# Graph-attention gating over sorted edges feeding a four-expert mixture layer

A Trainium2 kernel in raw Bass, and a series of changes to it. Each change is traced through the code, then its result is given.

`prepare` turns each edge into a word and a destination class in `hi_all` and `low_all`, and `rank` gives each edge its place by one-hot matmuls. In `rank` the vector engine writes one-hots group by group, four columns at a time, into `hot` and into `gone`, a ring of 16 rows; the tensor engine multiplies them, and the scalar engine supplies `steps` and copies counts. `pool_rows` scatters the edge words by place, `segment_max` and `segment_sum` walk the sorted chunks with a run-time trip count, and `route` and `combine` form the gates and weigh the expert outputs. Edges whose source is `TOKENS - 1` or above share one table row, so they are only counted, in `b.many`, and enter `sums` as its starting value. Explicit semaphores order the engines: the increments that are waited for ride on the producing instruction or DMA, and each engine waits for a count in its own stream.

## The inputs

The reference program's inputs, by name, type and shape:

~~~text
x: float32 [4, 64, 64, 256]
L0_ffn_W_gat: float32 [256, 16]
L0_ffn_att_src: float32 [4, 4]
L0_ffn_att_dst: float32 [4, 4]
L0_ffn_b_gat: float32 [16]
L0_ffn_ln_gamma: float32 [16]
L0_ffn_ln_beta: float32 [16]
L0_ffn_W1: float32 [4, 256, 512]
L0_ffn_b1: float32 [4, 512]
L0_ffn_W2: float32 [4, 512, 256]
L0_ffn_b2: float32 [4, 256]
L0_ffn_edge_index: int32 [2, 1048576]
~~~

## The kernel

This version passes the check below. Parts that the changes do not touch are left out, as marked.

~~~python
import numpy as np
import concourse.bass as bass
from concourse import mybir
F32 = mybir.dt.float32
BF16 = mybir.dt.bfloat16
I32 = mybir.dt.int32
ALU = mybir.AluOpType
ACT = mybir.ActivationFunctionType
AX = mybir.AxisListType
P = 128
IMAGES, SIDE, D = 4, 64, 256
M = SIDE * SIDE
TOKENS = IMAGES * M
TILES = TOKENS // P
PAIRS = TILES // 2
PAIRS_OF_IMAGE = M // P // 2
DC = D // P
BANK = 512
CORR_CHUNKS = M // BANK
EXPERTS, HEADS, HID = 4, 4, 512
HC = HID // P
GAT = HEADS * EXPERTS
TAB = HEADS + GAT + HEADS
LN_C_EPS, LN_T_EPS, LN_G_EPS = 1e-6, 1e-5, 1e-5
EDGES = 1048576
ECOLS = EDGES // P
ECHUNK = 512
EQ = 4
CHUNK = EQ * P
MAX_CHUNKS = EDGES // CHUNK + TILES
CHUNK_COLS = (MAX_CHUNKS + 8 + P - 1) // P
MOST_PAIRS = (MAX_CHUNKS + 3) // 4 * 2
CAPACITY = CHUNK_COLS * P * CHUNK
SENTINEL = 255
BIG = float(2 ** 21)
MASKED = -1.0e30
SUPER = P
GROUPS = SUPER // 4
SCAT = 128
SCAT_SEMS = 8
SUM_SLOTS = 4
RING_GROUPS, LAG = 4, 2
HI_AT = 7 * M + M // 2
LOW_AT = HI_AT + (ECOLS + SUPER) // 2
C_IDENT, C_RANK, C_ONES, C_IOTA = 0, P, 2 * P, 3 * P
C_DIAG = 5 * P
C_FOLD = C_DIAG + 64
C_CID = C_FOLD + 16
C_WINDOW = C_CID + CHUNK_COLS
C_BEFORE = C_WINDOW + 2 * P - 1
C_PICK = C_BEFORE + 3 * GROUPS
C_LIFT = C_PICK + GROUPS
C_ALL = C_LIFT + 1
C_NET = C_ALL
WIRES = P
HALF = WIRES // 2
UNIT_GROUPS = 4
SLOTS = 2
# ... lines 59 to 76 left out
GROUP_STAGES = group_stages()
TICKS = len(GROUP_STAGES) + 1
BLOCK_TICKS = [t for t, (p, k) in enumerate(GROUP_STAGES) if t > 0 and 2 * p <= HALF]
# ... lines 80 to 97 left out
C_TOTAL = C_NET + TICKS * WIRES
# ... lines 99 to 125 left out
STAGES = sort_stages()
N_STAGES = len(STAGES)
N_CARRIED = sum(k < p for p, k in STAGES)
# ... lines 129 to 147 left out
RUNS = rank_runs()
class Tally:
    def __init__(self, engine, sem, base=0):
        self.engine, self.sem, self.base, self.n = engine, sem, base, 0
    def mark(self, instruction):
        self.n += 1
        return instruction.then_inc(self.sem, 1)
    def wait(self):
        self.engine.wait_ge(self.sem, self.base + self.n)
    def then(self, instruction):
        self.mark(instruction)
        self.wait()
class Buffers:
    pass
def build(nc, x, w_gat, att_src, att_dst, b_gat, ln_gamma, ln_beta, w1, b1, w2, b2, edges, consts, out):
    sb = nc.alloc_sbuf_tensor
    sem = nc.alloc_semaphore
    def scratch(name, shape, dt=F32):
        return nc.dram_tensor(name, shape, dt, kind="Internal").ap()
# ... lines 167 to 198 left out
    psum = nc.alloc_psum_tensor("psum", [P, 8, BANK], F32)
# ... lines 200 to 202 left out
    def carve(first, shape, dt=F32):
        n = int(np.prod(shape))
        width = n if dt in (F32, I32) else n // 2
        v = arena[:, first:first + width]
        if dt is not F32:
            v = v.bitcast(dt)
        if len(shape) == 2:
            return v.rearrange("p (a b) -> p a b", a=shape[0])
        if len(shape) == 3:
            return v.rearrange("p (a b c) -> p a b c", a=shape[0], b=shape[1])
        return v
# ... lines 214 to 238 left out
def prepare(nc, b):
# ... lines 240 to 282 left out
    N_E = ECOLS // ECHUNK // 2
    SUBS = ECHUNK // 64
    N_X = TILES // 8
    with nc.Block() as block:
        @block.sync
        def _(sp):
            sp.dma_start(b.cst[:], b.consts[:, 0:C_ALL]).then_inc(const_in, 16)
            sp.dma_start(b.net[:].rearrange("p t w -> p (t w)"), b.consts[:, C_NET:]).then_inc(const_in, 16)
            for n, v in enumerate((b.att_src.rearrange("h e -> (h e)"), b.att_dst.rearrange("h e -> (h e)"), b.b_gat,
                                   b.ln_gamma, b.ln_beta)):
                sp.dma_start(b.gat[:, n, :], v.rearrange("(o k) -> o k", o=1).broadcast_to([P, GAT])).then_inc(
                    const_in, 16)
            sp.dma_start(b.wtab[:, :, HEADS:HEADS + GAT], b.w_gat.rearrange("(c p) n -> p c n", p=P)).then_inc(
                const_in, 16)
            with sp.Fori(0, N_E) as i:
                for s in range(2):
                    sp.wait_ge(edges_read, (i * 2 + s) if s == 0 else i * 2)
                    col = (i * 2 + s) * ECHUNK
                    sp.dma_start(src_in[:, s, :], edges_v[0, :, bass.ds(col, ECHUNK)]).then_inc(edge_in[s], 16)
                    sp.dma_start(dst_in[:, s, :], edges_v[1, :, bass.ds(col, ECHUNK)]).then_inc(edge_in[s], 16)
            for e in range(EXPERTS):
                with nc.allow_non_contiguous_dma("biases by hidden unit"):
                    sp.dma_start(b.b1s[:, e, :], b.b1[e].rearrange("(m p) -> p m", p=P)).then_inc(weight_in, 16)
            sp.dma_start(b.b2s[:], b.b2[:, :]).then_inc(weight_in, 16)
            for s in range(2):
                sp.dma_start(xs[s], x_q[s]).then_inc(x_in[s], 16)
            with sp.Fori(0, N_X) as i:
                for s in range(2):
                    sp.wait_ge(turned_copied, i * 2 + s + 1)
                    tok = (i * 2 + s) * 512
                    sp.dma_start(b.xnt_d[:, :, bass.ds(tok, 512)], xt[s]).then_inc(xt_out[s], 16)
                    sp.dma_start(b.hk_d[:, :, bass.ds(tok, 512)], ht[s]).then_inc(xt_out[s], 16)
                    nxt = ((i * 2 + s + 2) % (TILES // 4))
                    sp.dma_start(xs[s], x_q[bass.ds(nxt, 1)].rearrange("o p q d -> (o p) q d")).then_inc(x_in[s], 16)
            sp.wait_ge(fill_out, 64)
            sp.wait_ge(weight_in, 16 * (EXPERTS + 1))
            for s in range(2):
                sp.wait_ge(xt_out[s], 32 * N_X)
                sp.wait_ge(word_out[s], 16 * N_E)
                sp.wait_ge(x_in[s], 16 * (N_X + 1))
        @block.vector
        def _(dve):
# ... lines 325 to 342 left out
                                                   tmp[:].rearrange("p (h e) -> p h e", h=HEADS), AX.X, ALU.add))
            base = t.n
            STEPS = 5
            with dve.Fori(0, N_E) as i:
                for s in range(2):
                    k = i * 2 + s
                    t = Tally(dve, dve_step, base=k * STEPS + base)
                    dve.wait_ge(edge_in[s], (i + 1) * 32)
                    dve.wait_ge(word_out[s], i * 16)
                    dst, src = dst_in[:, s, :], src_in[:, s, :]
                    nc.vector.tensor_scalar(lo7, dst, P - 1, None, ALU.bitwise_and)
                    nc.vector.tensor_scalar(hi, dst, 7, None, ALU.logical_shift_right)
                    t.then(nc.vector.tensor_scalar(words[:, s, :], src, float(TOKENS - 1), 256.0, ALU.min, ALU.mult))
                    nc.vector.tensor_scalar(low_all[:, bass.ds(k * ECHUNK, ECHUNK)], lo7, 1.0, None, ALU.add)
                    nc.vector.tensor_scalar(beyond, hi, float(TILES), 8.0 * TILES, ALU.is_ge, ALU.mult)
                    t.then(nc.vector.tensor_scalar(code, src, float(TOKENS - 1), float(TILES), ALU.is_ge, ALU.mult))
                    t.then(nc.vector.tensor_tensor(code, code, hi, ALU.bitwise_or))
                    nc.vector.tensor_tensor(words[:, s, :], words[:, s, :], lo7, ALU.bitwise_or).then_inc(words_made, 1)
                    t.then(nc.vector.tensor_tensor(code, code, beyond, ALU.bitwise_or))
                    nc.vector.tensor_scalar(hi4, code, 3, None, ALU.logical_shift_right)
                    nc.vector.tensor_scalar(hi_all[:, bass.ds(k * ECHUNK, ECHUNK)], code, 512.0, None, ALU.min)
                    t.then(nc.vector.tensor_scalar(lo3, code, 7, None, ALU.bitwise_and))
                    for u in range(SUBS):
                        h = u % 2
                        dve.wait_ge(hot_used, k * SUBS + max(u - 1, 0))
                        cols = slice(u * 64, u * 64 + 64)
                        nc.vector.tensor_tensor(hot16[h], hi4[:, cols].unsqueeze(2).broadcast_to([P, 64, 16]),
                                                b.iota[:, 0:16].unsqueeze(1).broadcast_to([P, 64, 16]), ALU.is_equal)
                        nc.vector.tensor_tensor(hot8[h], lo3[:, cols].unsqueeze(2).broadcast_to([P, 64, 8]),
                                                     b.iota[:, 0:8].unsqueeze(1).broadcast_to([P, 64, 8]),
                                                     ALU.is_equal).then_inc(hot_ready, 1)
                    dve.wait_ge(hot_used, (k + 1) * SUBS)
# ... lines 375 to 378 left out
            X_STEPS = 7
# ... lines 380 to 400 left out
        def _(pe):
            pe.wait_ge(consts_cast, 1)
            with pe.Fori(0, 2 * N_E) as k:
                pe.wait_ge(edges_read, k)
                for u in range(SUBS):
                    pe.wait_ge(hot_ready, k * SUBS + u + 1)
                    l16 = hot16[u % 2].rearrange("p j b -> p (j b)")
                    l8 = hot8[u % 2].rearrange("p j b -> p (j b)")
                    for g in range(8):
                        last = nc.tensor.matmul(psum[:, 0, 0:64], l16[:, g * 128:g * 128 + 128],
                                                l8[:, g * 64:g * 64 + 64], start=(u == 0 and g == 0),
                                                stop=(u == SUBS - 1 and g == 7))
                    last.then_inc(hot_used, 1)
            with pe.Fori(0, N_X) as i:
                for s in range(2):
                    k = i * 2 + s
                    pe.wait_ge(normed, k + 1)
                    pe.wait_ge(turned_copied, k)
                    for c in range(DC):
                        for q in range(4):
                            nc.tensor.transpose(psum[:, xt_bank[s][c], q * P:q * P + P],
                                                xn[s][:, q, c * P:c * P + P], b.ident)
                            last = nc.tensor.matmul(psum[:, ht_bank[s][c], q * P:q * P + P],
                                                    xn[s][:, q, c * P:c * P + P], b.net[:, 0, :], start=True,
                                                    stop=True)
                    last.then_inc(turned, 1)
        @block.scalar
        def _(act):
            act.wait_ge(fill_ready, 1)
            fr = b.sorted_d.rearrange("(a p k) o -> a p (k o)", a=4, p=P)
            for a in range(4):
                act.dma_start(fr[a], fill).then_inc(fill_out, 16)
            with act.Fori(0, N_E) as i:
                for s in range(2):
                    k = i * 2 + s
                    act.wait_ge(words_made, k + 1)
                    act.dma_start(b.words_d[:, bass.ds(k * ECHUNK, ECHUNK)], words[:, s, :]).then_inc(word_out[s], 16)
            with act.Fori(0, N_X) as i:
                for s in range(2):
                    k = i * 2 + s
                    act.wait_ge(stats_ready, k + 1)
                    nc.scalar.activation(std[:, s, :], var, ACT.Sqrt).then_inc(std_ready, 1)
                    act.wait_ge(turned, k + 1)
                    act.wait_ge(xt_out[s], i * 32)
                    for c in range(DC):
                        nc.scalar.activation(xt[s][:, c, :], psum[:, xt_bank[s][c], :], ACT.Copy)
                        last = nc.scalar.activation(ht[s][:, c, :], psum[:, ht_bank[s][c], :], ACT.Copy)
                    last.then_inc(turned_copied, 1)
def rank(nc, b):
    sem, carve, psum = b.sem, b.carve, b.psum
    RING = 4 * RING_GROUPS
    PAIR_OF_HOTS = 2 * SUPER * P
# ... lines 453 to 495 left out
    SUPERS = ECOLS // SUPER
# ... lines 497 to 502 left out
    with nc.Block() as block:
        @block.vector
        def _(dve):
# ... lines 506 to 518 left out
            t.then(nc.vector.tensor_tensor(starts, ends, chunks, ALU.subtract))
            nc.vector.tensor_scalar(carry[:, 0, :], starts, float(CHUNK), None, ALU.mult).then_inc(base_ready, 1)
            t.then(nc.vector.tensor_scalar(loops_f[:, 1:2], ends[:, P - 1:P], float(SUM_SLOTS - 1), float(SUM_SLOTS),
                                           ALU.add, ALU.max))
# ... lines 523 to 529 left out
            t.then(nc.vector.tensor_reduce(tile_f, before, AX.X, ALU.add))
            nc.vector.tensor_scalar(tile_i, tile_f, float(TILES - 1), None, ALU.min).then_inc(small_made, 1)
            def one_hot(slot, n, super_):
                for j in range(4 * n, 4 * n + 4):
                    tile = hi_all[:, bass.ds(super_ * SUPER + j, 1)]
                    if slot == 0 and j == 0:
                        nc.vector.tensor_scalar(hot[slot][:, j, :], b.iota_bf[:, 0, :], tile, None, ALU.is_equal)
                        last = nc.vector.tensor_scalar(gone[:, (j - 1) % RING, :], b.iota_bf[:, 1, :], tile, None, ALU.is_equal)
                    else:
                        last = nc.vector.tensor_scalar(hot_pair(slot, j), b.iota_bf[:], tile, None, ALU.is_equal)
                last.then_inc(hot_ready, 1)
            def add_gone(k):
                dve.wait_ge(gone_used, (k + 1) * GROUPS)
                t = Tally(dve, gone_step, base=k * 3)
                sums, first, second = sums_of
                t.then(nc.vector.tensor_copy(sums[:, 0:P], psum[:, 5, 0:P]))
                t.then(nc.vector.tensor_tensor(first, sums[:, 0:P + 1], sums[:, 1:P + 2], ALU.subtract))
                t.then(nc.vector.tensor_tensor(second, first[:, 0:P], first[:, 1:P + 1], ALU.subtract))
                nc.vector.tensor_tensor(b.many[:], b.many[:], second, ALU.add).then_inc(many_ready, 1)
            for n in range(GROUPS):
                if n >= RING_GROUPS:
                    dve.wait_ge(gone_used, n - RING_GROUPS + 1)
                one_hot(0, n, 0)
            dve.wait_ge(gone_used, GROUPS + 1 - RING_GROUPS)
            with dve.Fori(0, SUPERS // 2) as i:
                for s in range(2):
                    k = i * 2 + s
                    dve.wait_ge(base_sum_ready, k + 1)
                    t = Tally(dve, digit_step, base=k * 5)
                    t.then(nc.vector.tensor_copy(base_i[0:3 * GROUPS, :], psum[0:3 * GROUPS, 6, 0:P]))
                    for d in range(3):
                        r = slice(d * GROUPS, (d + 1) * GROUPS)
                        t.then(nc.vector.tensor_scalar(digit_i[r, :], base_i[r, :], 8 * d, 255,
                                                       ALU.logical_shift_right, ALU.bitwise_and))
                    t.mark(nc.vector.tensor_copy(digits[0:3 * GROUPS, s, :], digit_i[0:3 * GROUPS, :]))
                    for g in range(GROUPS):
                        one_hot(1 - s, g, k + 1)
                        dve.wait_ge(gone_used, (k + 1) * GROUPS + g + 2 - RING_GROUPS)
                        dve.sem_inc(b.settled[0], 1)
                        dve.wait_ge(rank_ready, k * GROUPS + g + 1)
                        nc.vector.tensor_reduce(places[:, bass.ds(k * SUPER + g * 4, 4)],
                                                psum[:, g % 4, :].rearrange("p (q c) -> p q c", c=P), AX.X,
                                                ALU.max).then_inc(rank_used, 1)
                        if g == 1:
                            add_gone(k)
            dve.wait_ge(rank_used, SUPERS * GROUPS)
            for n in range(4):
                v = places[:, n * quarter:(n + 1) * quarter]
                t.then(nc.vector.tensor_scalar(over, v, BIG, 2.0 * BIG, ALU.is_lt, ALU.mult))
                if n >= 2:
                    dve.wait_ge(place_out[n % 2], 16)
# ... lines 581 to 586 left out
        def _(pe):
# ... lines 588 to 590 left out
            pe.wait_ge(base_ready, 1)
            def count(slot, g, bank):
                for j in range(4 * g, 4 * g + 4):
                    last = nc.tensor.matmul(psum[:, bank, 0:P], window[:, P - 1 - j:2 * P - 1 - j], hot[slot][:, j, :],
                                            start=(j == 0), stop=(j == SUPER - 1))
                return last
            def gone_by_token(super_, g, first=False):
                n = super_ * GROUPS + g
                pe.wait_ge(step_ready, n + 1)
                if g == 0 and not first:
                    pe.wait_ge(gone_step, super_ * 3 - 2)
                for j in range(4 * g, 4 * g + 4):
                    last = nc.tensor.matmul(psum[:, 5, 0:P], gone[:, (j - 1) % RING, :], steps[:, j % RING, :],
                                            start=(j == 0), stop=(j == SUPER - 1))
                last.then_inc(gone_used, 1)
            def bases(k, s):
                pe.wait_ge(count_copied, k + 1)
                pe.wait_ge(carry_ready, k)
                nc.tensor.matmul(psum[0:3 * GROUPS, 6, 0:P], lies_before, count_bf, start=True, stop=False)
                nc.tensor.matmul(psum[0:3 * GROUPS, 6, 0:P], b.ones[0:1, 0:3 * GROUPS], carry[0:1, s, :], start=False,
                                 stop=True).then_inc(base_sum_ready, 1)
                nc.tensor.matmul(psum[0:1, 7, 0:P], b.ones_bf[:, 0:1], count_bf, start=True, stop=False)
                nc.tensor.matmul(psum[0:1, 7, 0:P], b.ones[0:1, 0:1], carry[0:1, s, :], start=False,
                                 stop=True).then_inc(carry_sum_ready, 1)
            def ranks(k, s, first):
# ... lines 616 to 651 left out
            pe.wait_ge(many_ready, SUPERS)
            nc.tensor.transpose(psum[:, 5, 0:P], b.many[:], b.ident).then_inc(many_turned, 1)
        @block.scalar
        def _(act):
            def steps_of(super_, s):
                if not isinstance(super_, int):
                    act.wait_ge(step_ready, super_ * GROUPS)
                nc.scalar.activation(low_s[s], low_all[:, bass.ds(super_ * SUPER, SUPER)], ACT.Copy).then_inc(
                    low_copied, 1)
                act.wait_ge(low_copied, super_ + 1)
                for g in range(GROUPS):
                    n = super_ * GROUPS + g
                    if not (isinstance(n, int) and n < RING_GROUPS):
                        act.wait_ge(gone_used, n - (RING_GROUPS - 1))
                    for j in range(4 * g, 4 * g + 4):
                        last = nc.scalar.activation(steps[:, j % RING, :], b.iota, ACT.Relu,
                                                    bias=low_s[s][:, j:j + 1], scale=-1.0)
                    last.then_inc(step_ready, 1)
            steps_of(0, 0)
            with act.Fori(0, SUPERS // 2) as i:
                for s in range(2):
                    k = i * 2 + s
                    act.wait_ge(count_ready, k + 1)
                    act.wait_ge(carry_sum_ready, k)
                    nc.scalar.activation(count_bf, psum[:, 4, 0:P], ACT.Copy).then_inc(count_copied, 1)
                    act.wait_ge(carry_sum_ready, k + 1)
                    nc.scalar.activation(carry[0:1, 1 - s, :], psum[0:1, 7, 0:P], ACT.Copy).then_inc(carry_ready, 1)
                    steps_of(k + 1, 1 - s)
        @block.sync
        def _(sp):
            sp.wait_ge(small_made, 1)
            with nc.allow_non_contiguous_dma("a few words"):
                sp.dma_start(b.chunk_tile_d.rearrange("q p -> p q"), tile_i).then_inc(small_out, 16)
            sp.dma_start(b.loops_d[:, :], loops_i[0:1, :]).then_inc(small_out, 16)
            for n in range(4):
                sp.wait_ge(place_made, n + 1)
                sp.dma_start(b.place_d[:, n * quarter:(n + 1) * quarter], place_i[:, n % 2, :]).then_inc(
                    place_out[n % 2], 16)
            sp.wait_ge(small_out, 32)
            for s in range(2):
                sp.wait_ge(place_out[s], 32)
def pool_rows(nc, b):
# ... lines 694 to 732 left out
    def of(view, i):
        return view[bass.ds(i, 1)].rearrange("o p g d -> (o p) g d")
    PICK_AT, ADD_AT, DEV_AT, NORM_AT = 0, 4, 7, 8
    TURN_AT, TAB_AT, EXPERT_AT = 10, 11, 14
    STEPS = 8
    UNITS = M // WIRES // UNIT_GROUPS
    ROUNDS = UNITS // SLOTS
    PER_PAIR = ROUNDS * TICKS
    LAST_FIRST = (ROUNDS - 1) * TICKS + 1
    FRONT_STEPS = N_STAGES - 2
# ... lines 743 to 745 left out
    with nc.Block() as block:
        @block.sync
        def _(sp):
            def load_rows(i):
                sp.dma_start(rows[:], b.xnt_d[:, :, bass.ds(i * (2 * P), 2 * P)]).then_inc(rows_in, 16)
            def first_stages_done(i):
                for s in range(SLOTS):
                    sp.wait_ge(fe_ready[s], i * PER_PAIR + LAST_FIRST)
# ... lines 754 to 896 left out
        def _(dve):
# ... lines 898 to 919 left out
            def sort(i, after_first):
# ... lines 921 to 923 left out
                for s, (p, k) in enumerate(STAGES):
                    for g in range(2):
# ... lines 926 to 936 left out
                        nc.vector.tensor_tensor(hi_out, hi_in, lo_in, ALU.max)
                        nc.vector.tensor_tensor(lo_out, hi_in, lo_in, ALU.min).then_inc(sorted_[g], 1)
                    n_carried += k < p
                    if after_first and s == ADD_AT:
# ... lines 941 to 1051 left out
        @block.gpsimd
        def _(pool):
            per_sem = SCAT // SCAT_SEMS
            with pool.Fori(0, ECOLS // SCAT // 2) as i:
                for s in range(2):
                    for k in range(SCAT_SEMS):
                        pool.wait_ge(scattered[k], i * (2 * per_sem * 16) + (s * per_sem * 16 if s else 0))
                    pool.sem_inc(b.settled[1], 1)
                    col = (i * 2 + s) * SCAT
                    pool.dma_start(word_s[:, s, :], b.words_d[:, bass.ds(col, SCAT)]).then_inc(pool_in[s], 16)
                    pool.dma_start(place_s[:, s, :], b.place_d[:, bass.ds(col, SCAT)]).then_inc(pool_in[s], 16)
                    pool.wait_ge(pool_in[s], (i + 1) * 32)
                    pool.sem_inc(b.settled[1], 1)
                    for j in range(SCAT):
                        pool.indirect_dma_start(
                            out=b.sorted_d[:, :], out_offset=bass.IndirectOffsetOnAxis(ap=place_s[:, s, j:j + 1], axis=0),
                            in_=word_s[:, s, j:j + 1], in_offset=None, bounds_check=CAPACITY - 1,
                            oob_is_err=False).then_inc(scattered[j % SCAT_SEMS], 16)
            for k in range(SCAT_SEMS):
                pool.wait_ge(scattered[k], ECOLS // SCAT_SEMS * 16)
def newton(nc, t, r, tmp, v, std):
    t.then(nc.vector.reciprocal(r, std))
# ... lines 1074 to 1077 left out
def segment_max(nc, b):
# ... lines 1079 to 1102 left out
    def chunk(view, c):
        return view[bass.ds(c, 1)].rearrange("o p q -> (o p) q")
    with nc.Block() as block:
        @block.sync
        def _(sp):
            sp.dma_start(tiles_i[0:1, :], b.chunk_tile_d.rearrange("q p -> (q p)").rearrange("(o k) -> o k", o=1)
                         ).then_inc(setup_in, 16)
            sp.dma_start(loops_i[0:1, :], b.loops_d[:, :]).then_inc(setup_in, 16)
            sp.dma_start(table, b.table_d.rearrange("(t p) f -> p t f", p=P)).then_inc(setup_in, 16)
            sp.dma_start(b.last_row[:], b.table_d[TOKENS - 1:TOKENS, :].broadcast_to([P, TAB])).then_inc(setup_in, 16)
            for s in range(2):
                sp.dma_start(word[s], sorted_c[s]).then_inc(word_in[s], 16)
            sp.wait_ge(setup_in, 64)
            pairs = sp.value_load(loops_i[0:1, 0:1], min_val=1, max_val=MOST_PAIRS)
            with sp.Fori(0, pairs) as i:
                for s in range(2):
                    sp.wait_ge(source_ready, i * 2 + (s + 1))
                    sp.dma_start(word[s], chunk(sorted_c, i * 2 + (s + 2))).then_inc(word_in[s], 16)
                for s in range(2):
                    for q in range(EQ):
                        sp.wait_ge(got_in[s][q], (i + 1) * 16)
                    sp.dma_start(chunk(b.gathered_d, i * 2 + s), got[s].rearrange("p q f -> p (q f)")).then_inc(
                        store_out[s], 16)
            for s in range(2):
                sp.wait_ge(word_in[s], (pairs + 1) * 16)
                sp.sem_inc(b.settled[2], 1)
                sp.wait_ge(store_out[s], pairs * 16)
                sp.sem_inc(b.settled[2], 1)
        @block.vector
        def _(dve):
            def take_apart(i, s):
# ... lines 1134 to 1141 left out
                nc.vector.tensor_scalar(other[s], other[s], MASKED, None, ALU.mult).then_inc(dve_step, 1)
            dve.wait_ge(setup_in, 64)
            pairs = dve.value_load(loops_i[0:1, 0:1], min_val=1, max_val=MOST_PAIRS)
            t = Tally(dve, counted_step)
# ... lines 1146 to 1173 left out
        def _(pe):
            pe.wait_ge(setup_in, 64)
            pairs = pe.value_load(loops_i[0:1, 0:1], min_val=1, max_val=MOST_PAIRS)
            with pe.Fori(0, pairs) as i:
                for s in range(2):
                    pe.wait_ge(spread_ready, i * 2 + (s + 1))
                    pe.wait_ge(best_ready, i * 4 + (2 * s - 2 if s else 0))
                    for h in range(HEADS):
                        for q in range(EQ):
                            last = nc.tensor.transpose(psum[:, 4 * s + h, q * P:(q + 1) * P], spread[s][:, h, q, :],
                                                       b.ident)
                    last.then_inc(turned, 1)
        @block.gpsimd
        def _(pool):
            pool.wait_ge(setup_in, 64)
            pairs = pool.value_load(loops_i[0:1, 0:1], min_val=1, max_val=MOST_PAIRS)
            with pool.Fori(0, pairs) as i:
                for s in range(2):
                    pool.wait_ge(source_ready, i * 2 + (s + 1))
                    pool.wait_ge(spread_ready, (i * 2 + s) if s == 0 else i * 2)
                    pool.wait_ge(store_out[s], i * 16)
                    pool.sem_inc(b.settled[1], 1)
                    for q in range(EQ):
                        pool.indirect_dma_start(
                            out=got[s][:, q, :], out_offset=None, in_=b.table_d[:, :],
                            in_offset=bass.IndirectOffsetOnAxis(ap=source[s][:, q:q + 1], axis=0),
                            bounds_check=TOKENS - 1, oob_is_err=False).then_inc(got_in[s][q], 16)
def segment_sum(nc, b):
    sem, carve, psum = b.sem, b.carve, b.psum
    W = HEADS + GAT
# ... lines 1204 to 1211 left out
    at += CHUNK_COLS * P + 8
    raw = carve(at, [TILES, HEADS])
    at += TILES * HEADS
    R = range(SUM_SLOTS)
    word = [carve(at + 64 * s, [EQ], I32) for s in R]
    low = [carve(at + 64 * s + 4, [EQ], I32) for s in R]
    z = [carve(at + 64 * s + 8, [EQ, HEADS]) for s in R]
    at += 64 * SUM_SLOTS
    got = [carve(at + 96 * s, [EQ, TAB]) for s in R]
    at += 96 * SUM_SLOTS
    value = [carve(at + 80 * s, [EQ, W]) for s in R]
    at += 80 * SUM_SLOTS
    hot = [carve(at + 512 * s, [EQ, P]) for s in R]
    at += 512 * SUM_SLOTS
    hot_t = [carve(at + 512 * s, [EQ, P]) for s in R]
    at += 512 * SUM_SLOTS
    less = carve(at, [TILES, HEADS])
    at += TILES * HEADS
    assert at <= 6 * M
    sem_ = lambda n: sem("sum_" + n)
    setup_in, chunk_in = sem_("setup_in"), [sem_(f"chunk_in{s}") for s in R]
    info_step, low_ready, hot_ready, turned, copied, looked_up, z_step, exp_ready, value_ready, summed, added = (
        sem_("info_step"), sem_("low_ready"), sem_("hot_ready"), sem_("turned"), sem_("copied"), sem_("looked_up"),
        sem_("z_step"), sem_("exp_ready"), sem_("value_ready"), sem_("summed"), sem_("added"))
    counted_exp = sem_("counted_exp")
    sorted_c = b.sorted_d.rearrange("(c p q) o -> c p (q o)", p=P, q=EQ)
    N = SUM_SLOTS
    MOST = (MAX_CHUNKS + N) // N
    def chunk(view, c):
        return view[bass.ds(c, 1)].rearrange("o p q -> (o p) q")
    def leaky(dve, t, v):
        t.then(nc.vector.scalar_tensor_tensor(v, v, 0.2, v, ALU.mult, ALU.max))
    with nc.Block() as block:
        @block.sync
        def _(sp):
            sp.dma_start(tiles_i[0:1, :], b.chunk_tile_d.rearrange("q p -> (q p)").rearrange("(o k) -> o k", o=1)
                         ).then_inc(setup_in, 16)
            sp.dma_start(loops_i[0:1, :], b.loops_d[:, :]).then_inc(setup_in, 16)
            sp.wait_ge(setup_in, 32)
            rounds = sp.value_load(loops_i[0:1, 1:2], min_val=1, max_val=MOST)
            with sp.Fori(0, rounds) as i:
                for s in R:
                    sp.wait_ge(value_ready, i * N)
                    sp.dma_start(word[s], chunk(sorted_c, i * N + s)).then_inc(chunk_in[s], 16)
                    sp.dma_start(got[s].rearrange("p q f -> p (q f)"), chunk(b.gathered_d, i * N + s)).then_inc(
                        chunk_in[s], 16)
            for s in R:
                sp.wait_ge(chunk_in[s], rounds * 32)
                sp.sem_inc(b.settled[2], 1)
        @block.vector
        def _(dve):
            t = Tally(dve, info_step)
            t.then(nc.vector.tensor_copy(info[:, :, 0:HEADS], table[:, :, HEADS + GAT:]))
            t.then(nc.vector.tensor_tensor(raw, top, info[:, :, 0:HEADS], ALU.add))
            leaky(dve, t, raw)
            t.then(nc.vector.tensor_copy(info[:, :, HEADS:], raw))
            t.then(nc.vector.tensor_tensor(less, info[:, :, 0:HEADS],
                                           b.last_row[:, 0:HEADS].unsqueeze(1).broadcast_to([P, TILES, HEADS]),
                                           ALU.add))
            leaky(dve, t, less)
            t.then(nc.vector.tensor_tensor(less, less, raw, ALU.subtract))
            t.then(nc.vector.tensor_scalar(less, less, 0.0, None, ALU.min))
            dve.wait_ge(counted_exp, 1)
            t.then(nc.vector.tensor_tensor(sums[:, :, 0:HEADS], less,
                                           b.many[:].unsqueeze(2).broadcast_to([P, TILES, HEADS]), ALU.mult))
            for h in range(HEADS):
                for e in range(EXPERTS):
                    f = HEADS + h * EXPERTS + e
                    last = nc.vector.tensor_scalar(sums[:, :, f], sums[:, :, h], b.last_row[:, f:f + 1], None,
                                                   ALU.mult)
            last.then_inc(added, 1)
            dve.wait_ge(setup_in, 32)
            rounds = dve.value_load(loops_i[0:1, 1:2], min_val=1, max_val=MOST)
            with dve.Fori(0, rounds) as i:
                first = i * N
                for s in R:
                    dve.wait_ge(chunk_in[s], (i + 1) * 32)
                    nc.vector.tensor_scalar(low[s], word[s], 255, None, ALU.bitwise_and).then_inc(low_ready, 1)
                for s in R:
                    dve.wait_ge(low_ready, first + (s + 1))
                    dve.wait_ge(summed, first)
                    nc.vector.tensor_tensor(hot[s], b.iota.unsqueeze(1).broadcast_to([P, EQ, P]),
                                            low[s].unsqueeze(2).broadcast_to([P, EQ, P]),
                                            ALU.is_equal).then_inc(hot_ready, 1)
                for s in R:
# ... lines 1297 to 1309 left out
                for s in R:
                    dve.wait_ge(summed, first + (s + 1))
                    dve.wait_ge(added, first + (s + 1))
                    tile = dve.value_load(tiles_i[0:1, bass.ds(first + s, 1)], min_val=0, max_val=TILES - 1)
                    a = sums[:, bass.ds(tile, 1), :].rearrange("p o f -> p (o f)")
                    nc.vector.tensor_tensor(a, a, psum[:, 4 + s, 32:32 + W], ALU.add).then_inc(added, 1)
        @block.tensor
        def _(pe):
            pe.wait_ge(info_step, 4)
            pe.wait_ge(setup_in, 32)
            rounds = pe.value_load(loops_i[0:1, 1:2], min_val=1, max_val=MOST)
            with pe.Fori(0, rounds) as i:
                first = i * N
                for s in R:
                    pe.wait_ge(hot_ready, first + (s + 1))
                    pe.wait_ge(copied, first)
                    for q in range(EQ):
                        last = nc.tensor.transpose(psum[:, s, q * P:(q + 1) * P], hot[s][:, q, :], b.ident)
                    last.then_inc(turned, 1)
                for s in R:
                    pe.wait_ge(copied, first + (s + 1))
                    pe.wait_ge(z_step, first * 3)
                    pe.wait_ge(added, first + 1)
                    tile = pe.value_load(tiles_i[0:1, bass.ds(first + s, 1)], min_val=0, max_val=TILES - 1)
                    for q in range(EQ):
                        last = nc.tensor.matmul(psum[:, 4 + s, 8 * q:8 * q + 8], hot_t[s][:, q, :],
                                                info[:, bass.ds(tile, 1), :].rearrange("p o f -> p (o f)"),
                                                start=True, stop=True)
                    last.then_inc(looked_up, 1)
                for s in R:
                    pe.wait_ge(value_ready, first + (s + 1))
                    for q in range(EQ):
                        last = nc.tensor.matmul(psum[:, 4 + s, 32:32 + W], hot[s][:, q, :], value[s][:, q, :],
                                                start=(q == 0), stop=(q == EQ - 1))
                    last.then_inc(summed, 1)
        @block.scalar
        def _(act):
            act.wait_ge(setup_in, 32)
            rounds = act.value_load(loops_i[0:1, 1:2], min_val=1, max_val=MOST)
            act.wait_ge(info_step, 8)
            nc.scalar.activation(less, less, ACT.Exp).then_inc(counted_exp, 1)
            with act.Fori(0, rounds) as i:
                first = i * N
                for s in R:
                    act.wait_ge(turned, first + (s + 1))
                    act.wait_ge(looked_up, first)
                    nc.scalar.activation(hot_t[s].rearrange("p q e -> p (q e)"), psum[:, s, :], ACT.Copy).then_inc(
                        copied, 1)
                for s in R:
                    act.wait_ge(z_step, (first + (s + 1)) * 3)
                    act.wait_ge(summed, first)
                    nc.scalar.activation(value[s][:, :, 0:HEADS], z[s], ACT.Exp).then_inc(exp_ready, 1)
def route(nc, b):
    sem, carve, psum = b.sem, b.carve, b.psum
    W = HEADS + GAT
# ... lines 1365 to 1387 left out
    def per_token(v, n):
        return v.unsqueeze(2).broadcast_to([P, TILES, n])
    def per_column(v):
        return v.unsqueeze(1).broadcast_to([P, TILES, GAT])
    def by_head(v):
        return v.rearrange("p t (h e) -> p t h e", h=HEADS)
    with nc.Block() as block:
        @block.vector
        def _(dve):
# ... lines 1397 to 1399 left out
            t.then(v.scalar_tensor_tensor(own, own, 0.2, own, ALU.mult, ALU.max))
            v.tensor_tensor(own, own, info[:, :, HEADS:], ALU.subtract).then_inc(own_ready, 1)
            dve.wait_ge(own_exp, 1)
            t.then(v.tensor_tensor(inv, sums[:, :, 0:HEADS], own_w, ALU.add))
# ... lines 1404 to 1431 left out
            t.then(v.tensor_reduce(most, score, AX.X, ALU.max))
            v.tensor_tensor(score, score, per_token(most, EXPERTS), ALU.subtract).then_inc(less_ready, 1)
            t.then(v.tensor_scalar(place, place, 2.0, None, ALU.is_lt))
            dve.wait_ge(gate_exp, 1)
# ... lines 1436 to 1440 left out
        def _(act):
            act.wait_ge(own_ready, 1)
            nc.scalar.activation(own_w, own, ACT.Exp).then_inc(own_exp, 1)
            act.wait_ge(var_ready, 1)
            nc.scalar.activation(std, var, ACT.Sqrt).then_inc(std_ready, 1)
            act.wait_ge(less_ready, 1)
            nc.scalar.activation(gates, score, ACT.Exp).then_inc(gate_exp, 1)
def combine(nc, b):
    sem, carve = b.sem, b.carve
    Q, SLOTS = 2, 3
# ... lines 1451 to 1458 left out
    ROUNDS = TILES // Q
    LOOPS = ROUNDS // SLOTS
    with nc.Block() as block:
        @block.sync
        def _(sp):
            def load(n, s, before):
                if before is not None:
                    sp.wait_ge(out_done[s], before)
                sp.dma_start(y[s], y_q[bass.ds(n, 1)].rearrange("o p q e d -> (o p) q e d")).then_inc(y_in[s], 16)
                sp.dma_start(acc[s], x_q[bass.ds(n, 1)].rearrange("o p q d -> (o p) q d")).then_inc(y_in[s], 16)
            for s in range(SLOTS):
                load(s, s, None)
            with sp.Fori(1, LOOPS) as i:
                for s in range(SLOTS):
                    load(i * SLOTS + s, s, i * 16)
            for s in range(ROUNDS % SLOTS):
                load(LOOPS * SLOTS + s, s, LOOPS * 16)
            for s in range(SLOTS):
                sp.wait_ge(out_done[s], 16 * (LOOPS + (s < ROUNDS % SLOTS)))
        @block.vector
        def _(dve):
            def gate(n, s, round_):
                dve.wait_ge(y_in[s], (round_ + 1) * 32)
                for e in range(EXPERTS):
                    for q in range(Q):
                        k = n * Q + q
                        last = nc.vector.scalar_tensor_tensor(
                            acc[s][:, q, :], y[s][:, q, e, :],
                            gates[:, bass.ds(k, 1), e:e + 1].rearrange("p o k -> p (o k)"), acc[s][:, q, :],
                            ALU.mult, ALU.add)
                    last.then_inc(gated, 1)
                    dve.wait_ge(gated, n * EXPERTS + (e + 1))
            with dve.Fori(0, LOOPS) as i:
                for s in range(SLOTS):
                    gate(i * SLOTS + s, s, i)
            for s in range(ROUNDS % SLOTS):
                gate(LOOPS * SLOTS + s, s, LOOPS)
        @block.scalar
        def _(act):
            def store(n, s):
                act.wait_ge(gated, (n + 1) * EXPERTS)
                act.dma_start(out_q[bass.ds(n, 1)].rearrange("o p q d -> (o p) q d"), acc[s]).then_inc(
                    out_done[s], 16)
            with act.Fori(0, LOOPS) as i:
                for s in range(SLOTS):
                    store(i * SLOTS + s, s)
            for s in range(ROUNDS % SLOTS):
                store(LOOPS * SLOTS + s, s)
_ORDER = ["x", "L0_ffn_W_gat", "L0_ffn_att_src", "L0_ffn_att_dst", "L0_ffn_b_gat", "L0_ffn_ln_gamma",
          "L0_ffn_ln_beta", "L0_ffn_W1", "L0_ffn_b1", "L0_ffn_W2", "L0_ffn_b2", "L0_ffn_edge_index"]
def program(nc, inputs):
    arrays, args = {}, []
    for name in _ORDER:
        a = np.ascontiguousarray(inputs[name])
        arrays[f"in_{name}"] = a
        args.append(nc.dram_tensor(f"in_{name}", a.shape, mybir.dt.from_np(a.dtype), kind="ExternalInput").ap())
    c = shape_constants()
    arrays["in_constants"] = c
    args.append(nc.dram_tensor("in_constants", c.shape, F32, kind="ExternalInput").ap())
    args.append(nc.dram_tensor("out_0", (IMAGES, SIDE, SIDE, D), F32, kind="ExternalOutput").ap())
# ... lines 1519 to 1528 left out
~~~

## The check

Each version is built for the chip and then run in the instruction-level simulator with its race detector on. The run must end, and the outputs must be finite and agree with the reference within bounds. A version can fail by a data race (a PSUM bank conflict among them), a semaphore race, a deadlock, NaN or inf, wrong values, a read of memory that it has not written, or a refusal by the build. The simulator fills memory that was never written with NaN and refuses most reads of bytes that still belong to an earlier tile.

## Change 1, to the kernel above

~~~diff
--- before.py
+++ after.py
@@ -352,13 +352,13 @@
                     dst, src = dst_in[:, s, :], src_in[:, s, :]
                     nc.vector.tensor_scalar(lo7, dst, P - 1, None, ALU.bitwise_and)
                     nc.vector.tensor_scalar(hi, dst, 7, None, ALU.logical_shift_right)
+                    nc.vector.tensor_scalar(low_all[:, bass.ds(k * ECHUNK, ECHUNK)], lo7, 1.0, None, ALU.add)
                     t.then(nc.vector.tensor_scalar(words[:, s, :], src, float(TOKENS - 1), 256.0, ALU.min, ALU.mult))
-                    nc.vector.tensor_scalar(low_all[:, bass.ds(k * ECHUNK, ECHUNK)], lo7, 1.0, None, ALU.add)
-                    nc.vector.tensor_scalar(beyond, hi, float(TILES), 8.0 * TILES, ALU.is_ge, ALU.mult)
+                    nc.vector.tensor_scalar(beyond, hi, float(TILES), 2.0 * TILES, ALU.is_ge, ALU.mult)
                     t.then(nc.vector.tensor_scalar(code, src, float(TOKENS - 1), float(TILES), ALU.is_ge, ALU.mult))
-                    t.then(nc.vector.tensor_tensor(code, code, hi, ALU.bitwise_or))
+                    t.then(nc.vector.tensor_tensor(code, code, hi, ALU.add))
                     nc.vector.tensor_tensor(words[:, s, :], words[:, s, :], lo7, ALU.bitwise_or).then_inc(words_made, 1)
-                    t.then(nc.vector.tensor_tensor(code, code, beyond, ALU.bitwise_or))
+                    t.then(nc.vector.tensor_tensor(code, code, beyond, ALU.add))
                     nc.vector.tensor_scalar(hi4, code, 3, None, ALU.logical_shift_right)
                     nc.vector.tensor_scalar(hi_all[:, bass.ds(k * ECHUNK, ECHUNK)], code, 512.0, None, ALU.min)
                     t.then(nc.vector.tensor_scalar(lo3, code, 7, None, ALU.bitwise_and))
~~~

The change writes `low_all` from `lo7` ahead of the `words` instruction, combines `code`, `hi` and `beyond` by addition instead of bitwise OR, and makes `beyond` `2.0 * TILES`. Two things are to be checked: whether the instruction that writes `low_all` reads `lo7` only after its write has completed, and whether the added `code` puts every edge in the same class in `hi_all`, `hi4` and `lo3`.

In the changed order the vector engine issues the instruction that writes `lo7`, then `hi`, then the `low_all` instruction, which takes `lo7` as its input. The next wait on the engine's own `dve_step` is inside the `t.then` on `words`, one line below that read. The waits on `edge_in[s]` and `word_out[s]` count DMAs and stand before `lo7` is written. The Trainium skill's VectorE page states that program order and the DRAIN do not make a same-engine read after write safe. No wait orders the read of `lo7` after its write, so the detector stops here. That page measured stale data gone with one op between, and `hi` is one, so what fails is the detector's demand for a wait, not a measured stale read.

`TILES` is 128. For `hi` up to 127, a `code` of 0 or 128 shares no bit with it, so adding equals OR. For `hi` from 128, the sum is at least 384, past the 256 iota columns, and `hi4` is at least 48, past the 16 compared. `lo3` is unchanged, since 128 and 256 are multiples of 8. The classes agree; the race on `lo7` remains.

Verdict: it fails with a data race.

Result: the version failed with a data race.

~~~text
RaceCondition: Single-core race (core 0)
READ(arena) without proper synchronization with prior op WRITE(arena) which is DVE instruction #20, but this READ is only synchronized with DVE instructions through #19.
Prior Instruction I-194 : DVE TensorScalarPtr wait:S[word_out0]>=R[DVE_tmp_191] out=[dt.int32@arena_set+4096:[[40960, 128], [1, 512]]] in=[dt.int32@arena_set+1024:[[40960, 128], [1, 512]], 127] op0=AluOpType.bitwise_and reverse0=False op1=AluOpType.bypass reverse1=False apply_transpose=False is_tensor_scalar_addr=False is_scalar_tensor_tensor=False is_tensor_tensor_scan=False negate_second_output=False 
[cut]
~~~

## Change 2, to the kernel above

~~~diff
--- before.py
+++ after.py
@@ -563,9 +563,8 @@
                                                        ALU.logical_shift_right, ALU.bitwise_and))
                     t.mark(nc.vector.tensor_copy(digits[0:3 * GROUPS, s, :], digit_i[0:3 * GROUPS, :]))
                     for g in range(GROUPS):
+                        dve.wait_ge(gone_used, (k + 1) * GROUPS + g - RING_GROUPS + 1)
                         one_hot(1 - s, g, k + 1)
-                        dve.wait_ge(gone_used, (k + 1) * GROUPS + g + 2 - RING_GROUPS)
-                        dve.sem_inc(b.settled[0], 1)
                         dve.wait_ge(rank_ready, k * GROUPS + g + 1)
                         nc.vector.tensor_reduce(places[:, bass.ds(k * SUPER + g * 4, 4)],
                                                 psum[:, g % 4, :].rearrange("p (q c) -> p q c", c=P), AX.X,
~~~

The change places the vector engine's in-loop wait on `gone_used` before `one_hot`, with a count one lower, and drops the increment of `b.settled[0]`. Two things are to be checked: whether each `one_hot` overwrites rows of `gone` only after the matmuls of `gone_by_token` have read them, and whether the tensor engine can reach each awaited `gone_used` count without the `one_hot` that now follows the wait.

`GROUPS` is 32, and `gone` is read at row `(j - 1) % RING` with `RING` 16. Call the group being written N = `(k + 1) * GROUPS + g`. Its rows, 4N-1 to 4N+2 modulo 16, are those of group N-4. `gone_by_token` raises `gone_used` on the last matmul of each group, and the Trainium skill's TensorE page states that matmuls complete in program order, so a count of N-3 means that group N-4 has been read. The placed wait asks for exactly N-3; at `k` = 0 and `g` = 0 that is 29.

In the kernel above, the wait for N-3 also stood ahead of `one_hot` N, behind the previous group's `one_hot` or, for the first in-loop group, ahead of the `Fori`. So the tensor engine reaches it without that `one_hot`. Between the two positions lie the `rank_ready` wait, the reduce, `add_gone` and, at `g` = 0, the digit steps; these now run behind one wait fewer and keep their own waits on `rank_ready`, `gone_used` and `base_sum_ready`. The last of the old in-loop waits had no `one_hot` behind it. Group 0 of super `k + 1` needs `gone_step`; its count is first asked for at `g` = 4, after `add_gone(k)` at `g` = 1. No printed wait names `b.settled`, so the dropped increment signalled no data: `hot_ready`, `rank_used` and `many_ready` ride on the instructions that produce theirs.

Verdict: it passes the check.

Result: the version passed the check.

## Change 3, on top of change 2

~~~diff
--- before.py
+++ after.py
@@ -550,7 +550,6 @@
                 if n >= RING_GROUPS:
                     dve.wait_ge(gone_used, n - RING_GROUPS + 1)
                 one_hot(0, n, 0)
-            dve.wait_ge(gone_used, GROUPS + 1 - RING_GROUPS)
             with dve.Fori(0, SUPERS // 2) as i:
                 for s in range(2):
                     k = i * 2 + s
~~~

The change removes the vector engine's wait on `gone_used` that stands between the first `one_hot` loop and the `Fori`. Two things are to be checked: whether the wait before `one_hot(1 - s, g, k + 1)` at `k` = 0 and `g` = 0 asks for a count that protects the rows of `gone` it overwrites, and whether the instructions ahead of that wait touch nothing the removed wait guarded.

At `k` = 0 and `g` = 0 the in-loop wait asks for `(0 + 1) * 32 + 0 - 4 + 1` = 29, and the removed line asked for `GROUPS + 1 - RING_GROUPS` = 29. The `one_hot` behind it writes columns 0 to 3 of super 1, hence rows 15, 0, 1 and 2 of `gone`. Their previous holders are columns 112 to 115 of super 0, which is group 28. `gone_by_token` raises `gone_used` once per group, on the last matmul, so 29 means that group 28 has been read. The remaining wait gives the same protection, directly ahead of the write.

Ahead of it now run the wait on `base_sum_ready`, the copy from PSUM bank 6 into `base_i`, the three `digit_i` instructions and the copy into `digits`. The bank is ordered by `base_sum_ready`, which rides on the matmul that finishes it, and the steps between are ordered by `digit_step`. None of these instructions writes `gone`, whose reads `gone_used` counts. They run behind one wait fewer than in the version it starts from, and the tensor engine still reaches 29 before any in-loop `one_hot`, so no circle of waits arises.

Verdict: it passes the check.

Result: the version passed the check.

## Change 4, to the kernel above

~~~diff
--- before.py
+++ after.py
@@ -1185,7 +1185,7 @@
                     last.then_inc(turned, 1)
         @block.gpsimd
         def _(pool):
-            pool.wait_ge(setup_in, 64)
+            pool.wait_ge(setup_in, 48)
             pairs = pool.value_load(loops_i[0:1, 0:1], min_val=1, max_val=MOST_PAIRS)
             with pool.Fori(0, pairs) as i:
                 for s in range(2):
@@ -1225,15 +1225,12 @@
     at += 512 * SUM_SLOTS
     hot_t = [carve(at + 512 * s, [EQ, P]) for s in R]
     at += 512 * SUM_SLOTS
-    less = carve(at, [TILES, HEADS])
-    at += TILES * HEADS
     assert at <= 6 * M
     sem_ = lambda n: sem("sum_" + n)
     setup_in, chunk_in = sem_("setup_in"), [sem_(f"chunk_in{s}") for s in R]
     info_step, low_ready, hot_ready, turned, copied, looked_up, z_step, exp_ready, value_ready, summed, added = (
         sem_("info_step"), sem_("low_ready"), sem_("hot_ready"), sem_("turned"), sem_("copied"), sem_("looked_up"),
         sem_("z_step"), sem_("exp_ready"), sem_("value_ready"), sem_("summed"), sem_("added"))
-    counted_exp = sem_("counted_exp")
     sorted_c = b.sorted_d.rearrange("(c p q) o -> c p (q o)", p=P, q=EQ)
     N = SUM_SLOTS
     MOST = (MAX_CHUNKS + N) // N
@@ -1265,21 +1262,7 @@
             t.then(nc.vector.tensor_tensor(raw, top, info[:, :, 0:HEADS], ALU.add))
             leaky(dve, t, raw)
             t.then(nc.vector.tensor_copy(info[:, :, HEADS:], raw))
-            t.then(nc.vector.tensor_tensor(less, info[:, :, 0:HEADS],
-                                           b.last_row[:, 0:HEADS].unsqueeze(1).broadcast_to([P, TILES, HEADS]),
-                                           ALU.add))
-            leaky(dve, t, less)
-            t.then(nc.vector.tensor_tensor(less, less, raw, ALU.subtract))
-            t.then(nc.vector.tensor_scalar(less, less, 0.0, None, ALU.min))
-            dve.wait_ge(counted_exp, 1)
-            t.then(nc.vector.tensor_tensor(sums[:, :, 0:HEADS], less,
-                                           b.many[:].unsqueeze(2).broadcast_to([P, TILES, HEADS]), ALU.mult))
-            for h in range(HEADS):
-                for e in range(EXPERTS):
-                    f = HEADS + h * EXPERTS + e
-                    last = nc.vector.tensor_scalar(sums[:, :, f], sums[:, :, h], b.last_row[:, f:f + 1], None,
-                                                   ALU.mult)
-            last.then_inc(added, 1)
+            nc.vector.memset(sums, 0.0).then_inc(added, 1)
             dve.wait_ge(setup_in, 32)
             rounds = dve.value_load(loops_i[0:1, 1:2], min_val=1, max_val=MOST)
             with dve.Fori(0, rounds) as i:
@@ -1346,8 +1329,6 @@
         def _(act):
             act.wait_ge(setup_in, 32)
             rounds = act.value_load(loops_i[0:1, 1:2], min_val=1, max_val=MOST)
-            act.wait_ge(info_step, 8)
-            nc.scalar.activation(less, less, ACT.Exp).then_inc(counted_exp, 1)
             with act.Fori(0, rounds) as i:
                 first = i * N
                 for s in R:
~~~

The change lowers the gpsimd wait on `setup_in` in `segment_max` from 64 to 48, and in `segment_sum` starts `sums` at zero instead of at values computed from `b.many` and `b.last_row`. Two things are to be checked: whether `loops_i` has landed whenever `setup_in` reaches 48, and whether the edges counted in `b.many` reach `sums` by another path.

In `segment_max` the sync engine issues four DMAs that each add 16 to `setup_in`: `tiles_i`, `loops_i`, `table` and `b.last_row`. Only 64 covers all four. The Trainium skill's DMA page states that completion is not FIFO per issuing engine and that an intermediate count does not tell which bytes have landed. A count of 48 can be met by any three of them, for example the first three, the last three, or `tiles_i`, `table` and `b.last_row` with `loops_i` still in flight. In that last case the gpsimd engine takes `pairs` from `loops_i[0:1, 0:1]` before it has arrived. Different sets of increments can satisfy the one wait, which is a semaphore race, and on a chip the trip count could be stale too.

The second place holds another fault. An edge with a source of `TOKENS - 1` or above gets a `code` of at least 128, so `hi4` is at least 16 and matches none of the 16 columns in `hot16`. It is counted in `b.many`, and the deleted lines brought that count into `sums`; the loop adds only sorted chunks. Those sums would be short, but that shows only when outputs are compared. The gpsimd wait on `setup_in` is met first.

Verdict: it fails with a semaphore race.

Result: the version failed with a semaphore race.

~~~text
SemaphoreRace: Pool (I-19102) waits for semaphore $190 max_setup_in >= 48, which can be met by SP (I-18800) (incremented it to 16), SP (I-18801) (incremented it to 32), SP (I-18802) (incremented it to 48) and also by SP (I-18801) (incremented it to 32), SP (I-18802) (incremented it to 48), SP (I-18803) (incremented it to 64): on hardware the wait may pass after either.
~~~
